# A change to a kernel

A Trainium2 kernel in raw Bass. Each change is traced through the code before it is run; then its result is given, and at the end why.

## The inputs

From the reference program:

~~~python
kernel_name = 'mk_seq_preln_d1_jaxref_r4_1ec1fd'
~~~

The reference program's inputs, by name, type and shape:

~~~text
L0_attn_u: float32 [2, 4096, 256]
L0_attn_W_in: float32 [4640, 256]
L0_attn_conv_w: float32 [4352, 4]
L0_attn_conv_b: float32 [4352]
L0_attn_z_bias: float32 [256]
L0_attn_D: float32 [32]
L0_attn_W_out: float32 [256, 256]
L0_ffn_weight: float32 [256, 256]
L0_ffn_bias: float32 [256]
L0_ffn_delta_w: float32 [256, 8]
L0_ffn_delta_act: float32 [1]
~~~

## The kernel

This version passes the check below. Parts that the changes do not touch are left out, as marked.

~~~python
from contextlib import ExitStack
import concourse.bass as bass
from concourse import mybir
ALU = mybir.AluOpType
ACT = mybir.ActivationFunctionType
F32, F16, BF16, I32 = mybir.dt.float32, mybir.dt.float16, mybir.dt.bfloat16, mybir.dt.int32
AX = mybir.AxisListType
P = 128
D = 256
KT = D // P
NH = 32
HD = D // NH
NS = 64
T = 512
Q = 64
NC = T // Q
NSUB = T // P
NP = NH // 2
TAPS = 4
HALO = 4
QUART = NH // 2 // NSUB
HT = T // 2
HX = P + HALO
QB = 32
NQB = D // QB
EPS = 1e-5
TINY = 1e-30
U_SCALE = 1024.0
W_EXP = 13
EXPONENT = 0x7F800000
MAGIC = 1.5 * 2.0 ** 22
LN2 = 0.6931471805599453
CH_B, CH_C, CH_Z, CH_A = D, D + NH * NS, D + 2 * NH * NS, 2 * D + 2 * NH * NS
PARTS = [(0, 0), (0, 1), (1, 0)]
class Steps:
    def __init__(self, sem, names, lead=0):
        self.sem, self.names, self.lead = sem, names.split(), lead
    def after(self, name, turn):
        return (turn + self.lead) * len(self.names) + self.names.index(name) + 1
# ... lines 40 to 49 stand in the diff
    NBLK = NB * BPB
    NG = NBLK * NP
    T_LAST = (NBLK - 1) * NSUB
    u_v = u.rearrange("b (n p) d -> (b n) p d", p=P)
    out_v = out.rearrange("b (n p) d -> (b n) p d", p=P)
    with ExitStack() as ctx:
        def sb(name, shape, dt=F32):
            return ctx.enter_context(nc.sbuf_tensor(name, shape, dt))
        def sem(name):
            return ctx.enter_context(nc.semaphore(name))
        wpair_d = nc.dram_tensor("wpair_d", [NP + 2, P, 2 * KT * 2 * P], F16).ap()
        par_d = nc.dram_tensor("par_d", [NP + 2, P, 10], F32).ap()
        cs_d = nc.dram_tensor("cs_d", [NBLK, NH, 3, T], BF16).ap()
        ecs_d = nc.dram_tensor("ecs_d", [NBLK, NH, T], F32).ap()
        y_d = nc.dram_tensor("y_d", [NG, P, 2 * Q], F32).ap()
        CF = sb("CF", [P, constf.shape[1]])
        CB = sb("CB", [P, 768], BF16)
        ident = CF[:, 0:128]
        selh = CF[0:NH, 128:256]
        maskj = CF[0:NH, 256:272]
        csreset = CF[0:NH, 272:272 + P]
        keep = CF[:, 272 + P:272 + P + NG]
        identb = CB[:, 0:128]
        negmask = CB[:, 128:640]
        onesb = CB[0:3, 640:768]
        WX = sb("WX", [P, 2, KT, 2, P], F16)
        WZ = sb("WZ", [P, 2, KT, 2, P], F16)
        WA = sb("WA", [P, 2, KT, 2, P], F16)
        PX = sb("PX", [P, 2, 5])
        UZ = sb("UZ", [P, 2])
        UA = sb("UA", [P, 2])
        ZB = sb("ZB", [P, 2])
        DSK = sb("DSK", [P, 2])
        WOT = sb("WOT", [P, 2, D])
        WQT = sb("WQT", [P, KT, 3, D], BF16)
        FBP = sb("FBP", [3, D], BF16)
        UT = [sb(f"UT{e}", [P, KT, 2, HALO + T], F16) for e in range(2)]
        X = [sb(f"X{e}", [P, NSUB, D]) for e in range(2)]
        WDT = [sb(f"WDT{e}", [P, NSUB, NH]) for e in range(2)]
        XS = [sb(f"XS{e}", [P, 2, T]) for e in range(2)]
        GZ = [sb(f"GZ{e}", [P, 2, T]) for e in range(2)]
        D0 = sb("D0", [P, 2 * NP, HD, NC + 1])
        SST = sb("SST", [P, NP, HD])
        POW = sb("POW", [P, 1])
        SPARE = sb("SPARE", [P, 1])
        LNA = [sb("UA_in", [P, D]), sb("XN", [P, D]), sb("STA", [P, 6]), sb("MVA", [P, 2]),
               sb("VEA", [P, 1]), sb("RSTDA", [P, 1])]
        XT = sb("XT", [P, 2, P])
        ZT = sb("ZT", [P, 2, 2, P])
        AB = sb("AB", [NH, 8, P])
        CSP = sb("CSP", [NH, 3, P], BF16)
        DM = sb("DM", [NH, NP, 2])
        UC = sb("UC", [P, D])
        YL = sb("YL", [P, 2, 2, 2, Q])
        ECS = sb("ECS", [P, 2, P])
        GT = sb("GT", [P, 2, P])
        LNC = [sb("XR", [P, D]), sb("XNC", [P, D]), sb("STC", [P, 6]), sb("MVC", [P, 2]),
               sb("VEC", [P, 1]), sb("RSTDC", [P, 1])]
        QX = sb("QX", [P, 2 * D])
        QM = sb("QM", [P, 2 * D])
        QE = sb("QE", [P, 3, 2 * NQB])
        XQ = sb("XQ", [P, D], BF16)
        XQT = sb("XQT", [P, KT, P], BF16)
        OUT = sb("OUT", [P, D])
        WP = [sb(f"WP{e}", [P, 2, KT, 2, P], F16) for e in range(2)]
        PAR = [sb(f"PAR{e}", [P, 2, 5]) for e in range(2)]
        ROWS = [sb(f"ROWS{e}", [12, T], BF16) for e in range(2)]
        ROWM = [sb(f"ROWM{e}", [12, NSUB, 2, Q], BF16) for e in range(2)]
        BC = [sb(f"BC{e}", [P, 2, T]) for e in range(2)]
        XD = [sb(f"XD{e}", [P, NSUB, 80]) for e in range(2)]
        XW = [sb(f"XW{e}", [P, NSUB, 32]) for e in range(2)]
        YSB = [sb(f"YSB{e}", [P, 2 * Q]) for e in range(2)]
        BTK = sb("BTK", [P, NSUB, P])
        TAP = [sb(f"TAP{tile}", [P, T]) for tile in range(2)]
        LM = sb("LM", [P, T])
        MM = sb("MM", [P, T])
# ... lines 126 to 136 stand in the diff
        FDA = sb("FDA", [P, 1])
        FS = sb("FS", [P, 3, 2 * NQB + 1])
        FB = sb("FB", [1, D])
        FBS = sb("FBS", [1, 3, D], BF16)
        FBR = sb("FBR", [1, 2, D])
        ps = [ctx.enter_context(nc.psum_tensor(f"ps{i}", [P, 2, 512], F32)) for i in range(4)]
        psB, psC = ps[0], ps[1]
        psS = ps[2][:, 0, :]
        psT = ps[2][:, 1, :]
        psZ = psT[:, 0:D]
        psW = psT[:, D:D + NH]
        psQ = psT[:, D + NH:D + NH + P].bitcast(BF16)
        psN = ps[3][:, 0, 0:P]
        psO = ps[3][:, 0, P:P + D]
        psD0 = ps[3][:, 0, P + D:P + D + NH]
# ... lines 152 to 167 stand in the diff
        o_act = Steps(sem("o_act"), "tanh down up")
        o_pe = Steps(sem("o_pe"), "wout wq")
        h_dve = Steps(sem("h_dve"), "halo")
        a_dve = Steps(sem("a_dve"), "stats aggr eps norm ut_low x20 x10 x00 x21 x11 x01 "
                                    "relu dt cs tail dm p1 r1 p2 r2 p3 d0", lead=1)
        a_act = Steps(sem("a_act"), "ut_high x30 x31 abs z0 z1 ez lz sig e ln wd ecs x_tok wdt", lead=1)
        a_pe = Steps(sem("a_pe"), "ut x a z x_tok wdt d0", lead=1)
        a_pool = Steps(sem("a_pool"), "rstd xs gate", lead=1)
        f_pe = Steps(sem("f_pe"), "b c", lead=2)
        f_act = Steps(sem("f_act"), "b3 b c3 c", lead=2)
        f_dve = Steps(sem("f_dve"), "b1 b c1 c", lead=2)
        f_pool = Steps(sem("f_pool"), "b xd xw c", lead=2)
        b_pe = Steps(sem("b_pe"), "b_tok n scores0 decay scores", lead=2)
        y_pe = Steps(sem("y_pe"), "y", lead=2)
        b_act = Steps(sem("b_act"), "b_tok l", lead=2)
        y_act = Steps(sem("y_act"), "y", lead=2)
        b_dve = Steps(sem("b_dve"), "carry dat scan sp save m", lead=2)
        c_dve = Steps(sem("c_dve"), "res stats aggr eps norm amax floor expo inv step xs clip bits clamp up q "
                                    "xq out", lead=1)
        c_act = Steps(sem("c_act"), "xqt", lead=1)
# ... lines 188 to 194 stand in the diff
        def run_blocks(engine, quarter, last, start=None):
            def begin(b, p):
                if start is not None:
                    start(b, p)
            begin(1, 1)
            quarter(0, 0, 0, c=False, rest=False, first=True)
            with engine.Fori(1, NSUB) as i:
                quarter(0, i, 0, c=False, rest=False)
            begin(2, 0)
            quarter(1, 0, 1, rest=False)
            with engine.Fori(1, NSUB) as i:
                quarter(1, i, 1)
            if NBLK > 4:
                with engine.Fori(0, (NBLK - 4) // 2) as k:
                    for p in range(2):
                        begin(k * 2 + 3 + p, 1 - p)
                        with engine.Fori(0, NSUB) as i:
                            quarter(k * 2 + 2 + p, i, p)
            begin(NBLK - 1, 1)
            with engine.Fori(0, NSUB) as i:
                quarter(NBLK - 2, i, 0)
            with engine.Fori(0, NSUB) as i:
                quarter(NBLK - 1, i, 1, a=False)
            last()
# ... lines 219 to 225 stand in the diff
                           allow_slow_non_contiguous=True).then_inc(ld_const, 16)
            for ct in range(2):
                heads = d_skip[ct * (P // HD):(ct + 1) * (P // HD)].rearrange("(h a b) -> h a b", a=1, b=1)
                sync.dma_start(DSK[:, ct:ct + 1], heads.broadcast_to([P // HD, HD, 1]),
                               allow_slow_non_contiguous=True).then_inc(ld_const, 16)
            sync.dma_start(WO[:, :, :], w_out.rearrange("(k p) c -> p k c", p=P)).then_inc(ld_const, 16)
            sync.dma_start(FW[:, :].rearrange("p (k c) -> p k c", k=2),
                           f_w.rearrange("(k p) c -> p k c", p=P)).then_inc(ld_const, 16)
            sync.dma_start(FDW[:, :, :], f_dw.rearrange("(k p) c -> p k c", p=P)).then_inc(ld_const, 16)
            sync.dma_start(FDA[:, :], f_da.rearrange("(a b) -> a b", a=1).broadcast_to([P, 1])).then_inc(ld_const, 16)
            sync.dma_start(FB[:, :], f_b.rearrange("(a n) -> a n", a=1)).then_inc(ld_const, 16)
            for e in range(2):
# ... lines 238 to 265 stand in the diff
            sync.wait_ge(st_w.sem, st_w.done(NP * 2))
            sync.dma_start(wpair_d[NP:NP + 2], wpair_d[0:2]).then_inc(st_w.sem, 16)
            sync.dma_start(par_d[NP:NP + 2], par_d[0:2]).then_inc(st_w.sem, 16)
            sync.wait_ge(st_w.sem, st_w.done(NP * 2 + 2))
            def load_weights(e, s, g):
                sync.wait_ge(f_pe.sem, f_pe.after("c", g - 2))
                sync.dma_start(WP[e][:, :, :, :, :].rearrange("p t k a m -> p (t k a m)"),
                               wpair_d[s]).then_inc(ld_wp[e], 16)
                sync.wait_ge(f_dve.sem, f_dve.after("c", g - 2))
                sync.dma_start(PAR[e][:, :, :].rearrange("p a b -> p (a b)"), par_d[s]).then_inc(ld_wp[e], 16)
            def load_rows_of(e, g):
                sync.wait_ge(b_pe.sem, b_pe.after("decay", g - 2))
                rows = cs_d.rearrange("n h a t -> (n h) a t")[bass.ds(g * 2, 2)]
                sync.dma_start(ROWS[e][6:12, :], rows.rearrange("h a t -> (h a) t")).then_inc(ld_rows[e], 16)
                for half in range(2):
                    sync.dma_start(ROWM[e][half * 3:half * 3 + 3, :, :, :],
                                   rows.rearrange("h a (s c l) -> c a s h l", s=NSUB, c=2)[half]
                                   ).then_inc(ld_rows[e], 16)
            def store_y(e, g):
                sync.wait_ge(y_act.sem, y_act.after("y", g))
                sync.dma_start(y_d[g], YSB[e][:, :]).then_inc(st_y[e].sem, 16)
            def load_a(t):
                src = u_v[t % (NBLK * NSUB)]
                sync.wait_ge(a_dve.sem, a_dve.after("norm", t - 1))
                sync.dma_start(LNA[0][:, :], src).then_inc(ld_u, 16)
            def store_sums(b, i, t):
                cols = bass.ds(i * P, P)
                sync.wait_ge(a_dve.sem, a_dve.after("p3", t))
                sync.dma_start(cs_d[b][:, :, cols], CSP[:, :, :]).then_inc(st_cs.sem, 16)
                sync.dma_start(ecs_d[b][:, cols], AB[:, 6, :]).then_inc(st_cs.sem, 16)
            def load_c(b, i, t):
                for e in range(2):
                    sync.wait_ge(st_y[e].sem, st_y[e].done(b * (NP // 2) + NP // 2))
                sync.wait_ge(c_pool.sem, c_pool.after("gate", t - 1))
                for ct in range(2):
                    pairs = y_d[bass.ds(b * NP + ct * (NP // 2), NP // 2)].rearrange("g (s c q) x -> s c g q x", s=NSUB, c=2)
                    for chunk in range(2):
                        sync.dma_start(YL[:, ct, chunk, :, :].rearrange("p w l -> p (w l)"),
                                       pairs[at(i), chunk].rearrange("a g q x -> (a g) q x")).then_inc(ld_y, 16)
                    heads = ecs_d[b][ct * (P // HD):(ct + 1) * (P // HD), bass.ds(i * P, P)].unsqueeze(1)
                    sync.dma_start(ECS[:, ct, :], heads.broadcast_to([P // HD, HD, P])).then_inc(ld_y, 16)
                sync.wait_ge(c_dve.sem, c_dve.after("res", t - 1))
                sync.dma_start(UC[:, :], u_v[t]).then_inc(ld_uc, 16)
            def store_c(t):
                sync.wait_ge(c_dve.sem, c_dve.after("out", t))
                sync.dma_start(out_v[t], OUT[:, :]).then_inc(st_out.sem, 16)
            def quarter(b, i, p, a=True, c=True, rest=True, first=False):
                t, j, g = b * NSUB + i, i * QUART, b * NP + i * QUART
                for s in range(QUART):
                    e = s % 2
                    if s == 0:
                        sync.wait_ge(st_cs.sem, st_cs.done((b + 1) * (NSUB * CS_DMAS)))
# ... lines 318 to 332 left out
            with sync.Fori(0, NSUB) as i:
# ... lines 334 to 341 left out
            with sync.Fori(1, NSUB) as i:
# ... lines 343 to 347 left out
            sync.wait_ge(st_out.sem, st_out.done(NBLK * NSUB))
        def norm_stats(dve, steps, turn, buffers):
            src, _, st, mv, ve, _ = buffers
            nc.vector.bn_stats(st[:, :], src[:, :]).then_inc(steps.sem, 1)
            dve.wait_ge(steps.sem, steps.after("stats", turn))
            nc.vector.memset(ve[:, :], EPS)
            nc.vector.bn_aggr(mv[:, :], st[:, :]).then_inc(steps.sem, 1)
            dve.wait_ge(steps.sem, steps.after("aggr", turn))
            nc.vector.tensor_tensor(ve[:, :], ve[:, :], mv[:, 1:2], ALU.add).then_inc(steps.sem, 1)
        def norm_apply(dve, steps, turn, buffers, root):
            src, dst, _, mv, _, rstd = buffers
            dve.wait_ge(root.sem, root.after("rstd", turn))
            nc.vector.tensor_scalar(dst[:, :], src[:, :], mv[:, 0:1], rstd[:, :], ALU.subtract, ALU.mult
                                    ).then_inc(steps.sem, 1)
        def quantise(dve, steps, turn, src, n, down, begin=True, end=True):
            def then(ins, name):
                ins.then_inc(steps.sem, 1)
                dve.wait_ge(steps.sem, steps.after(name, turn))
            q, m = QX[:, 0:n * QB], QM[:, 0:n * QB]
# ... lines 367 to 369 left out
            if begin:
                then(nc.vector.tensor_reduce(e, blocks(src), AX.X, ALU.max, apply_absolute_value=True), "amax")
                then(nc.vector.tensor_scalar(e, e, TINY, None, ALU.max), "floor")
                then(nc.vector.tensor_scalar(e.bitcast(I32), e.bitcast(I32), EXPONENT, None, ALU.bitwise_and), "expo")
                nc.vector.tensor_scalar(inv.bitcast(I32), e.bitcast(I32), -1.0, float(256 << 23),
                                        ALU.mult, ALU.add).then_inc(steps.sem, 1)
                nc.vector.tensor_scalar(step.bitcast(I32), e.bitcast(I32), float(-(2 << 23)), None, ALU.add
                                        ).then_inc(steps.sem, 1)
                dve.wait_ge(steps.sem, steps.after("inv", turn))
                spread = inv.unsqueeze(2).broadcast_to([P, n, QB])
                if down.shape[1] == 1:
                    then(nc.vector.scalar_tensor_tensor(blocks(q), blocks(src), down, spread, ALU.mult, ALU.mult), "xs")
                else:
                    dve.wait_ge(steps.sem, steps.after("step", turn))
                    then(nc.vector.tensor_tensor(inv, inv, down, ALU.mult), "inv2")
                    then(nc.vector.tensor_tensor(blocks(q), blocks(src), spread, ALU.mult), "xs")
                then(nc.vector.tensor_scalar(q, q, 6.0, -6.0, ALU.min, ALU.max), "clip")
            if end:
                then(nc.vector.tensor_scalar(m.bitcast(I32), q.bitcast(I32), EXPONENT, None, ALU.bitwise_and), "bits")
                then(nc.vector.tensor_scalar(m, m, 1.0, 4.0, ALU.max, ALU.min), "clamp")
                then(nc.vector.scalar_tensor_tensor(q, m, MAGIC, q, ALU.mult, ALU.add), "up")
                then(nc.vector.scalar_tensor_tensor(q, m, -MAGIC, q, ALU.mult, ALU.add), "q")
        def conv_taps(dve, steps, turn, tap, par, dst, names):
            for k, name in zip(reversed(range(len(names))), names):
                nc.vector.scalar_tensor_tensor(dst, tap(k), par[:, k:k + 1], dst,
                                               ALU.mult, ALU.add).then_inc(steps.sem, 1)
                if k:
                    dve.wait_ge(steps.sem, steps.after(name, turn))
        def halves(ap):
            return ap.rearrange("p (h t) -> p h t", h=2)
        def pair_tap(ps_tile):
            return lambda k: ps_tile[:, :, k + 1:k + 1 + HT]
        def x_tap(ct):
            return lambda k: psX[:, ct * HX + k + 1:ct * HX + k + 1 + P]
# ... lines 404 to 430 stand in the diff
                then(v.tensor_copy(dst[:, :, :, 0, :], t), "high")
                then(v.tensor_tensor(dst[:, :, :, 1, :], t, dst[:, :, :, 0, :], ALU.subtract), "low")
# ... lines 433 to 448 stand in the diff
            dve.wait_ge(ld_const, N_CONST * 16)
            dve.wait_ge(o_pe.sem, o_pe.after("wout", 0))
            v.tensor_copy(WOT[:, :, :], ps[1][:, 0, :].rearrange("p (a b) -> p a b", a=2)).then_inc(o_dve.sem, 1)
            dve.wait_ge(o_act.sem, o_act.after("up", 0))
            quantise(dve, o_dve, 0, FW[:, :], 2 * NQB, FS[:, 2, 0:2 * NQB])
            wq = QX[:, 0:512].rearrange("p (n q) -> p n q", q=QB)
            then(v.tensor_tensor(wq, wq, QE[:, 2, 0:2 * NQB].unsqueeze(2).broadcast_to([P, 2 * NQB, QB]),
                                 ALU.mult), "wq")
            then(v.tensor_tensor(wq, wq, FS[:, 1, 0:2 * NQB].unsqueeze(2).broadcast_to([P, 2 * NQB, QB]),
                                 ALU.mult), "wq2")
            then(v.tensor_scalar(QX[:, 0:512], QX[:, 0:512], FS[:, 1, 2 * NQB:2 * NQB + 1], None, ALU.mult), "wq3")
            dve.wait_ge(o_pe.sem, o_pe.after("wq", 0))
            t = ps[2][:, 0, :].rearrange("p (a b) -> p a b", a=2)
            r = QM[:, 0:512].rearrange("p (a b) -> p a b", a=2)
            then(v.tensor_copy(WQT[:, :, 0, :], t), "p1")
            then(v.tensor_tensor(r, t, WQT[:, :, 0, :], ALU.subtract), "r1")
            then(v.tensor_copy(WQT[:, :, 1, :], r), "p2")
            then(v.tensor_tensor(r, r, WQT[:, :, 1, :], ALU.subtract), "r2")
            then(v.tensor_copy(WQT[:, :, 2, :], r), "p3")
            then(v.tensor_copy(FBS[:, 0, :], FB[:, :]), "b1")
            then(v.tensor_tensor(FBR[:, 0, :], FB[:, :], FBS[:, 0, :], ALU.subtract), "s1")
            then(v.tensor_copy(FBS[:, 1, :], FBR[:, 0, :]), "b2")
            then(v.tensor_tensor(FBR[:, 1, :], FBR[:, 0, :], FBS[:, 1, :], ALU.subtract), "s2")
            v.tensor_copy(FBS[:, 2, :], FBR[:, 1, :]).then_inc(o_dve.sem, 1)
            dve.sem_inc(a_dve.sem, a_dve.turns(0))
            dve.sem_inc(f_dve.sem, f_dve.turns(0))
            dve.sem_inc(b_dve.sem, b_dve.turns(0))
            def conv_b(e, g):
                dve.wait_ge(f_pool.sem, f_pool.after("b", g))
                conv_taps(dve, f_dve, g, pair_tap(psB), PAR[e][:, 0, :], halves(BC[e][:, 0, :]), ("b1", "b"))
            def conv_c(e, g):
                dve.wait_ge(f_pool.sem, f_pool.after("c", g))
                conv_taps(dve, f_dve, g, pair_tap(psC), PAR[e][:, 1, :], halves(BC[e][:, 1, :]), ("c1", "c"))
            def back(e, slot, d_slot, g):
                def after(name):
                    dve.wait_ge(b_dve.sem, b_dve.after(name, g))
                v.tensor_scalar(DAT[:, :, 0], SST[:, slot, :], keep[:, at(g)], None, ALU.mult).then_inc(b_dve.sem, 1)
# ... lines 486 to 491 left out
                v.tensor_tensor_scan(SC[:, :, :].rearrange("n p c -> n (p c)"),
                                     D0[:, d_slot, :, :].rearrange("n p c -> n (p c)"),
# ... lines 494 to 501 left out
                v.tensor_copy(SST[:, slot, :], SC[:, :, NC]).then_inc(b_dve.sem, 1)
# ... lines 503 to 505 left out
            def halo(b, p):
                dve.wait_ge(a_dve.sem, a_dve.after("ut_low", b * NSUB - 1))
                dve.wait_ge(f_pe.sem, f_pe.after("c", b * NP - NP - 1))
                v.tensor_scalar(UT[p][:, :, :, 0:HALO], UT[1 - p][:, :, :, T:T + HALO], keep[:, at(b * NP)], None,
                                ALU.mult).then_inc(h_dve.sem, 1)
            def a_then(t):
                def then(ins, name):
                    ins.then_inc(a_dve.sem, 1)
                    dve.wait_ge(a_dve.sem, a_dve.after(name, t))
# ... lines 515 to 518 left out
            def a_low(p, i, t):
                dve.wait_ge(a_pe.sem, a_pe.after("ut", t))
                dve.wait_ge(a_act.sem, a_act.after("ut_high", t))
                cols = bass.ds(i * P + HALO, P)
                v.scalar_tensor_tensor(UT[p][:, :, 1, cols], psU.rearrange("p (k t) -> p k t", k=KT), U_SCALE,
                                       UT[p][:, :, 0, cols], ALU.mult, ALU.subtract).then_inc(a_dve.sem, 1)
            def a_conv(t, ct):
                dve.wait_ge(a_act.sem, a_act.after("abs", t))
                conv_taps(dve, a_dve, t, x_tap(ct), PX[:, ct, :], XT[:, ct, :],
                          (f"x2{ct}", f"x1{ct}", f"x0{ct}"))
            def a_sums(t):
# ... lines 530 to 532 left out
                then(v.tensor_scalar(AB[:, 0, :], psA, UA[0:NH, 0:1], 0.0, ALU.mult, ALU.max), "relu")
# ... lines 534 to 537 left out
                v.tensor_tensor(AB[:, 7, :].rearrange("h (c l) -> h c l", l=Q),
                                cs[:, :, Q - 1:Q].broadcast_to([NH, 2, Q]), cs,
                                ALU.subtract).then_inc(a_dve.sem, 1)
            def a_parts(t):
                then = a_then(t)
                dve.wait_ge(st_cs.sem, st_cs.done(t * CS_DMAS))
# ... lines 544 to 548 left out
            def a_chunks(t):
                dve.wait_ge(a_act.sem, a_act.after("ecs", t))
                ends = AB[:, 6, :].rearrange("h (a c l) -> h a c l", a=1, l=Q)[:, :, :, Q - 1]
                v.tensor_tensor(DM[:, :, :], ends.broadcast_to([NH, NP, 2]),
                                maskj.unsqueeze(2).broadcast_to([NH, NP, 2]), ALU.mult
                                ).then_inc(a_dve.sem, 1)
            def a_d0(p, i, t):
                dve.wait_ge(a_pe.sem, a_pe.after("d0", t))
                d = psD0.rearrange("n (j a c) -> n j a c", a=1, c=2)
                chunks = bass.ds(i * 2 + 1, 2)
                if p:
                    v.tensor_scalar(D0[:, 0:1, :, chunks], d[:, NP - 1:NP].broadcast_to([P, 1, HD, 2]),
                                    1.0, None, ALU.mult)
                    i = v.tensor_scalar(D0[:, NP + 1:2 * NP, :, chunks], d[:, 0:NP - 1].broadcast_to([P, NP - 1, HD, 2]),
                                        1.0, None, ALU.mult)
                else:
                    i = v.tensor_scalar(D0[:, 1:NP + 1, :, chunks], d.broadcast_to([P, NP, HD, 2]),
# ... lines 566 to 577 left out
            def c_round(t):
                quantise(dve, c_dve, t, LNC[1][:, :], NQB, FS[:, 2, 2 * NQB:2 * NQB + 1], begin=False)
                v.tensor_tensor(XQ[:, :].rearrange("p (n q) -> p n q", q=QB),
                                QX[:, 0:D].rearrange("p (n q) -> p n q", q=QB),
                                QE[:, 2, 0:NQB].unsqueeze(2).broadcast_to([P, NQB, QB]), ALU.mult
                                ).then_inc(c_dve.sem, 1)
            def c_out(t):
                dve.wait_ge(c_pe.sem, c_pe.after("ffn", t))
                dve.wait_ge(st_out.sem, st_out.done(t))
                v.tensor_tensor(OUT[:, :], psO, LNC[0][:, :], ALU.add).then_inc(c_dve.sem, 1)
            def quarter(b, i, p, a=True, c=True, rest=True, first=False):
                t, j, g = b * NSUB + i, i * QUART, b * NP + i * QUART
                ta, tc, tr = t + NSUB, t - NSUB, t - NSUB - 1
                for s in range(QUART):
                    e = s % 2
                    conv_b(e, g + s)
# ... lines 594 to 603 left out
                    if not (first and s == 0):
                        back(1 - e, j + s, j + s + p * NP, g + s - 1)
# ... lines 606 to 622 left out
            with dve.Fori(0, NSUB) as i:
# ... lines 624 to 633 left out
            with dve.Fori(0, NSUB + 1) as i:
# ... lines 635 to 640 left out
        def _(pool):
            g_ = nc.gpsimd
            pool.wait_ge(ld_const, N_CONST * 16)
            g_.memset(POW[:], -0.5).then_inc(zeroed, 1)
            pool.sem_inc(f_pool.sem, f_pool.turns(0))
            pool.sem_inc(a_pool.sem, a_pool.turns(0))
            pool.sem_inc(c_pool.sem, c_pool.turns(0))
# ... lines 648 to 652 left out
            def operands(e, p, j, g):
                pool.wait_ge(y_pe.sem, y_pe.after("y", g - 2))
                for half in range(2):
                    rows = slice(half * Q, (half + 1) * Q)
                    xd = XD[e][rows, :, :].rearrange("p s (h x) -> p s h x", h=2)
                    i = g_.tensor_copy(xd[:, :, :, half * 16:half * 16 + HD],
                                       X[p][rows, :, bass.ds(j * 16, 16)].rearrange("p s (h q) -> p s h q", q=HD))
                i.then_inc(f_pool.sem, 1)
                for half in range(2):
                    rows = slice(half * Q, (half + 1) * Q)
                    i = g_.tensor_tensor(
                        XW[e][rows, :, half * 16:half * 16 + 16].rearrange("p s (h q) -> p s h q", q=HD),
                        X[p][rows, :, bass.ds(j * 16, 16)].rearrange("p s (h q) -> p s h q", q=HD),
                        WDT[p][rows, :, bass.ds(j * 2, 2)].unsqueeze(3).broadcast_to([Q, NSUB, 2, HD]), ALU.mult)
                i.then_inc(f_pool.sem, 1)
            def root(waits, dst, steps, t):
                pool.wait_ge(waits.sem, waits.after("eps", t))
                g_.tensor_tensor(dst[5][:, :], dst[4][:, :], POW[:, :], ALU.pow).then_inc(steps.sem, 1)
            def a_gate(p, i, t):
                cols = bass.ds(i * P, P)
# ... lines 673 to 675 left out
                g_.tensor_tensor(XS[p][:, :, cols], XT[:, :, :], DSK[:, :].unsqueeze(2).broadcast_to([P, 2, P]),
# ... lines 677 to 691 left out
            def c_gate(p, i, t):
                cols = bass.ds(i * P, P)
                c_then(g_.tensor_tensor(GT[:, :, :], GT[:, :, :], XS[p][:, :, cols], ALU.add), "yx", t)
                c_then(g_.tensor_tensor(GT[:, :, :], GT[:, :, :], GZ[p][:, :, cols], ALU.mult), "gate", t)
            def quarter(b, i, p, a=True, c=True, rest=True, first=False):
                t, j, g = b * NSUB + i, i * QUART, b * NP + i * QUART
# ... lines 698 to 719 left out
            with pool.Fori(0, NSUB) as i:
# ... lines 721 to 723 left out
            with pool.Fori(0, NSUB) as i:
# ... lines 725 to 730 left out
        def _(act):
            a_ = nc.scalar
            act.wait_ge(ld_const, N_CONST * 16)
            a_.activation(FS[:, 0, 0:2 * NQB], FDW[:, :, :].rearrange("p a b -> p (a b)"), ACT.Tanh, scale=4.0)
            a_.activation(FS[:, 0, 2 * NQB:], FDA[:, :], ACT.Tanh, scale=4.0).then_inc(o_act.sem, 1)
            act.wait_ge(o_act.sem, o_act.after("tanh", 0))
            a_.activation(FS[:, 2, :], FS[:, 0, :], ACT.Exp, scale=-0.5 * LN2).then_inc(o_act.sem, 1)
            a_.activation(FS[:, 1, :], FS[:, 0, :], ACT.Exp, scale=0.5 * LN2).then_inc(o_act.sem, 1)
            a_.preload_act_table_set("natural_log_exp_and_others")
            act.sem_inc(a_act.sem, a_act.turns(0))
            act.sem_inc(f_act.sem, f_act.turns(0))
            act.sem_inc(b_act.sem, b_act.turns(0))
            act.sem_inc(y_act.sem, y_act.turns(0))
            act.sem_inc(c_act.sem, c_act.turns(0))
            def conv_begin(tap, par, dst):
                return a_.activation(dst, tap(3), ACT.Identity, bias=par[:, 4:5], scale=par[:, 3:4])
            def conv_start(e, g, tile):
# ... lines 748 to 752 left out
                a_.activation(halves(TAP[tile][:, :]), pair_tap(t)(2), ACT.Copy, scale=PAR[e][:, tile, 2:3]
# ... lines 754 to 761 left out
            def outputs(e, h, g):
                act.wait_ge(y_pe.sem, y_pe.after("y", g))
                act.wait_ge(st_y[e].sem, st_y[e].done(h))
                a_.activation(YSB[e][:, :], psS[:, 0:P], ACT.Copy).then_inc(y_act.sem, 1)
            def a_high(p, i, t):
                act.wait_ge(a_pe.sem, a_pe.after("ut", t))
                a_.activation(UT[p][:, :, 0, bass.ds(i * P + HALO, P)], psU.rearrange("p (k t) -> p k t", k=KT),
                              ACT.Copy, scale=U_SCALE).then_inc(a_act.sem, 1)
            def a_begin(t):
                act.wait_ge(a_pool.sem, a_pool.after("gate", t - 1))
                act.wait_ge(a_pe.sem, a_pe.after("a", t))
                for ct in range(2):
                    conv_begin(x_tap(ct), PX[:, ct, :], XT[:, ct, :]).then_inc(a_act.sem, 1)
                a_.activation(AB[:, 1, :], psA, ACT.Abs, scale=UA[0:NH, 0:1]).then_inc(a_act.sem, 1)
                act.wait_ge(a_pe.sem, a_pe.after("z", t))
                for ct in range(2):
                    a_.activation(ZT[:, 0, ct, :], psZ[:, ct * P:(ct + 1) * P], ACT.Identity, bias=ZB[:, ct:ct + 1],
                                  scale=UZ[:, ct:ct + 1]).then_inc(a_act.sem, 1)
            def a_exps(t):
                def then(ins, name):
                    ins.then_inc(a_act.sem, 1)
                    act.wait_ge(a_act.sem, a_act.after(name, t))
                act.wait_ge(a_act.sem, a_act.after("z1", t))
                then(a_.activation(ZT[:, 1, :, :], ZT[:, 0, :, :], ACT.Exp, scale=-1.0), "ez")
                then(a_.activation(ZT[:, 1, :, :], ZT[:, 1, :, :], ACT.Ln, bias=1.0), "lz")
                a_.activation(ZT[:, 1, :, :], ZT[:, 1, :, :], ACT.Exp, scale=-1.0).then_inc(a_act.sem, 1)
                then(a_.activation(AB[:, 2, :], AB[:, 1, :], ACT.Exp, scale=-1.0), "e")
                a_.activation(AB[:, 3, :], AB[:, 2, :], ACT.Ln, bias=1.0).then_inc(a_act.sem, 1)
            def a_decays(t):
                act.wait_ge(a_dve.sem, a_dve.after("tail", t))
                a_.activation(AB[:, 1, :], AB[:, 7, :], ACT.Exp).then_inc(a_act.sem, 1)
                act.wait_ge(st_cs.sem, st_cs.done(t * CS_DMAS))
                a_.activation(AB[:, 6, :], AB[:, 5, :], ACT.Exp).then_inc(a_act.sem, 1)
            def a_tokens(p, i, t):
                act.wait_ge(a_pe.sem, a_pe.after("wdt", t))
                a_.activation(X[p][:, bass.ds(i, 1), :], psZ.unsqueeze(1), ACT.Copy).then_inc(a_act.sem, 1)
                a_.activation(WDT[p][:, bass.ds(i, 1), :], psW.unsqueeze(1), ACT.Copy).then_inc(a_act.sem, 1)
# ... lines 799 to 801 left out
            def quarter(b, i, p, a=True, c=True, rest=True, first=False):
                t, g, h = b * NSUB + i, b * NP + i * QUART, b * (NP // 2) + i * (QUART // 2)
# ... lines 804 to 823 left out
                        a_tokens(1 - p, i, ta)
                    if s == 2 and rest:
                        c_tokens(tr)
            with act.Fori(0, NSUB) as i:
                a_high(0, i, i)
                a_begin(i)
                a_exps(i)
                a_decays(i)
                a_tokens(0, i, i)
            def last():
                outputs(0, NG // 2 - 1, NG - 2)
                b_tokens(NG - 1)
                decays(NG - 1)
                outputs(1, NG // 2 - 1, NG - 1)
            run_blocks(act, quarter, last)
            with act.Fori(0, NSUB + 1) as i:
                c_tokens(i + (T_LAST - 1))
        @blk.tensor
        def _(pe):
            mm = nc.tensor.matmul
            pe.wait_ge(ld_const, N_CONST * 16)
            def transpose(dst, src, idt=None):
                k = src.shape[0]
                return nc.tensor.transpose(dst, src, (ident if idt is None else idt)[0:k, 0:k])
            def transpose_rows(turn):
                pe.wait_ge(w_dve.sem, w_dve.after("scaled", turn))
                for tile in range(2):
                    for k in range(KT):
                        o = (tile * KT + k) * P
                        i = transpose(ps[0][:, 0, o:o + P], QX[:, o:o + P])
                i.then_inc(w_pe.sem, 1)
            for k in range(KT):
                for ct in range(2):
                    i = transpose(ps[1][:, 0, ct * D + k * P:ct * D + (k + 1) * P], WO[:, k, ct * P:(ct + 1) * P])
# ... lines 858 to 864 stand in the diff
                for k in range(KT):
                    i = transpose(ps[2][:, 0, k * D + ot * P:k * D + (ot + 1) * P],
                                  QX[:, ot * D + k * P:ot * D + (k + 1) * P])
            i.then_inc(o_pe.sem, 1)
            pe.sem_inc(f_pe.sem, f_pe.turns(0))
            pe.sem_inc(b_pe.sem, b_pe.turns(0))
            pe.sem_inc(y_pe.sem, y_pe.turns(0))
            pe.sem_inc(a_pe.sem, a_pe.turns(0))
            pe.sem_inc(c_pe.sem, c_pe.turns(0))
            pe.wait_ge(ld_fb, 48)
            pe.wait_ge(o_dve.sem, o_dve.after("b3", 0))
            def products(dst, w, utp, cols):
                n = 0
                for k in range(KT):
                    for wp, up in PARTS:
                        i = mm(dst, w[:, k, wp, :], utp[:, k, up, cols], start=n == 0, stop=n == KT * len(PARTS) - 1)
                        n += 1
                return i
            def project(ps_tile, w, p, middle=None):
                for half in range(2):
                    if half and middle is not None:
                        middle()
                    i = products(ps_tile[:, half, 0:HALO + HT], w, UT[p], slice(half * HT, half * HT + HALO + HT))
                return i
            def project_b(e, p, h, g):
                pe.wait_ge(ld_wp[e], (h + 1) * (WP_DMAS * 16))
                pe.wait_ge(f_dve.sem, f_dve.after("b", g - 1))
                project(psB, WP[e][:, 0], p).then_inc(f_pe.sem, 1)
            def project_c(e, p, g):
                pe.wait_ge(f_dve.sem, f_dve.after("c", g - 1))
                project(psC, WP[e][:, 1], p,
                        lambda: pe.wait_ge(y_act.sem, y_act.after("y", g - 2))).then_inc(f_pe.sem, 1)
            def scores(e, h):
                for sub in range(NSUB):
# ... lines 899 to 942 left out
            def a_transpose(t):
                pe.wait_ge(a_dve.sem, a_dve.after("norm", t))
                for k in range(KT):
                    i = transpose(psU[:, k * P:(k + 1) * P], LNA[1][:, k * P:(k + 1) * P])
                i.then_inc(a_pe.sem, 1)
            def a_project(p, i, t, g):
                pe.wait_ge(a_act.sem, a_act.after("ut_high", t))
                pe.wait_ge(a_dve.sem, a_dve.after("ut_low", t))
                for ct in range(2):
                    x = products(psX[:, ct * HX:(ct + 1) * HX], WX[:, ct], UT[p], bass.ds(i * P, HX))
                x.then_inc(a_pe.sem, 1)
                products(psA, WA[:, 0, :, :, 0:NH], UT[p], bass.ds(i * P + HALO, P)).then_inc(a_pe.sem, 1)
# ... lines 955 to 958 left out
                for ct in range(2):
                    x = products(psZ[:, ct * P:(ct + 1) * P], WZ[:, ct], UT[p], bass.ds(i * P + HALO, P))
# ... lines 961 to 978 left out
            def c_transpose(t):
                pe.wait_ge(c_act.sem, c_act.after("xqt", t - 1))
                pe.wait_ge(c_dve.sem, c_dve.after("xq", t))
                for k in range(KT):
                    i = transpose(psQ[:, k * P:(k + 1) * P], XQ[:, k * P:(k + 1) * P], identb)
                i.then_inc(c_pe.sem, 1)
            def c_linear(t):
                pe.wait_ge(c_act.sem, c_act.after("xqt", t))
                mm(psO, onesb, FBP[:, :], start=True, stop=False)
                for k in range(KT):
                    for part in range(3):
                        i = mm(psO, XQT[:, k, :], WQT[:, k, part, :], start=False,
                               stop=k == KT - 1 and part == 2)
# ... lines 992 to 994 left out
            def quarter(b, i, p, a=True, c=True, rest=True, first=False):
                t, g, h = b * NSUB + i, b * NP + i * QUART, b * (NP // 2) + i * (QUART // 2)
# ... lines 997 to 1060 left out
            with pe.Fori(0, NSUB) as i:
# ... lines 1062 to 1066 left out
            with pe.Fori(0, NSUB + 1) as i:
# ... lines 1068 to 1073 left out
def constants(n_batch, length):
    import numpy as np
    n_pairs = n_batch * (length // T) * NP
    cf = np.zeros((P, 272 + P + n_pairs), np.float32)
    cf[:, 0:128] = np.eye(P)
    head = np.arange(NH)[:, None]
    cf[0:NH, 128:256] = head % 2 == np.arange(P)[None, :] // NS
    cf[0:NH, 256:272] = head // 2 == np.arange(NP)[None, :]
    cf[0:NH, 272:272 + P] = np.arange(P) % Q != 0
    cf[:, 272 + P:] = np.arange(n_pairs) // NP % (length // T) != 0
# ... lines 1084 to 1094 left out
def kernel(**inputs):
# ... lines 1096 to 1110 left out
    out = nc.dram_tensor("out_0", [n_batch, length, D], F32, kind="ExternalOutput").ap()
# ... lines 1112 to 1114 left out
~~~

## The check

Each version is built for the chip and then run in the instruction-level simulator with its race detector on. The run must end, and the outputs must be finite and agree with the reference within bounds. A version can fail by a data race, a semaphore race, a deadlock, NaN or inf, wrong values, a read of memory that it has not written, or a refusal by the build. The simulator fills memory that was never written with NaN and refuses most reads of bytes that still belong to an earlier tile.

## Change 1, to the kernel above

~~~diff
--- before.py
+++ after.py
@@ -40,10 +40,10 @@
     def turns(self, n):
         return (n + self.lead) * len(self.names)
 class Dmas:
-    def __init__(self, sem):
-        self.sem = sem
+    def __init__(self, sem, lead=1):
+        self.sem, self.lead = sem, lead
     def done(self, n):
-        return n * 16 + 16
+        return n * 16 + self.lead * 16
 def build(nc, u, w_in, conv_w, conv_b, z_bias, d_skip, w_out, f_w, f_b, f_dw, f_da, constf, constb, out):
     NB, L, _ = u.shape
     BPB = L // T
@@ -126,11 +126,11 @@
         DAT = sb("DAT", [P, HD, NC + 1])
         SC = sb("SC", [P, HD, NC + 1])
         SP = [sb(f"SP{e}", [P, NSUB, 96]) for e in range(2)]
-        WR = sb("WR", [P, 2, D])
-        CWR = sb("CWR", [P, 2, 5])
+        WR = [sb(f"WR{e}", [P, 2, D]) for e in range(2)]
+        CWR = [sb(f"CWR{e}", [P, 2, 5]) for e in range(2)]
         WS = sb("WS", [P, 4, 2])
-        WHL = sb("WHL", [P, 2, KT, 2, P], F16)
-        WPAR = sb("WPAR", [P, 2, 5])
+        WHL = [sb(f"WHL{e}", [P, 2, KT, 2, P], F16) for e in range(2)]
+        WPAR = [sb(f"WPAR{e}", [P, 2, 5]) for e in range(2)]
         WO = sb("WO", [P, 2, D])
         FW = sb("FW", [P, 2 * D])
         FDW = sb("FDW", [P, 2, NQB])
@@ -152,16 +152,17 @@
         psU = ps[3][:, 1, 0:D]
         psX = ps[3][:, 1, 0:2 * HX]
         psA = ps[3][0:NH, 1, 2 * HX:2 * HX + P]
-        ld_const, ld_w, ld_fb = sem("ld_const"), sem("ld_w"), sem("ld_fb")
+        ld_const, ld_fb = sem("ld_const"), sem("ld_fb")
+        ld_w = [sem("ld_w0"), sem("ld_w1")]
         ld_u, ld_uc = sem("ld_u"), sem("ld_uc")
-        st_w, st_cs, st_out = Dmas(sem("st_w")), Dmas(sem("st_cs")), Dmas(sem("st_out"))
+        st_w, st_cs, st_out = Dmas(sem("st_w"), lead=3), Dmas(sem("st_cs")), Dmas(sem("st_out"))
         st_y = [Dmas(sem("st_y0")), Dmas(sem("st_y1"))]
         ld_wp = [sem("ld_wp0"), sem("ld_wp1")]
         ld_rows = [sem("ld_rows0"), sem("ld_rows1")]
         ld_y = sem("ld_y")
         WP_DMAS, ROW_DMAS, Y_DMAS, CS_DMAS = 2, 3, 6, 2
         zeroed = sem("zeroed")
-        w_dve = Steps(sem("w_dve"), "max floor expo scale undo scaled high low cw par", lead=1)
+        w_dve = Steps(sem("w_dve"), "max floor expo scale undo scaled high low cw par", lead=2)
         w_pe = Steps(sem("w_pe"), "transposed")
         o_dve = Steps(sem("o_dve"), "wout amax floor expo inv step inv2 xs clip bits clamp up q wq wq2 wq3 "
                                     "p1 r1 p2 r2 p3 b1 s1 b2 s2 b3")
@@ -188,7 +189,6 @@
         c_pe = Steps(sem("c_pe"), "proj xqt ffn", lead=1)
         c_pool = Steps(sem("c_pool"), "yo yd yx gate rstd", lead=1)
         blk = ctx.enter_context(nc.Block())
-        WTURNS = NP + 3
         N_CONST = 2 + 1 + 2 + 5 + 4
         def at(i):
             return bass.ds(i, 1)
@@ -219,7 +219,7 @@
         @blk.sync
         def _(sync):
             for dmas in (st_w, st_out, st_cs, *st_y):
-                sync.sem_inc(dmas.sem, 16)
+                sync.sem_inc(dmas.sem, dmas.done(0))
             sync.dma_start(CF[:, :], constf).then_inc(ld_const, 16)
             sync.dma_start(CB[:, :], constb[:, 0:768]).then_inc(ld_const, 16)
             sync.dma_start(ZB[:, :], z_bias.rearrange("(c p) -> p c", p=P),
@@ -238,28 +238,38 @@
                 sync.dma_start(ROWS[e][0:6, :], constb[0:6, 768:768 + T]).then_inc(ld_const, 16)
                 sync.dma_start(ROWM[e][6:12, :, :, :].rearrange("r s h l -> r (s h l)"),
                                constb[6:12, 768 + T:768 + 2 * T]).then_inc(ld_const, 16)
-            def load_rows(base0, base1, turn):
-                sync.wait_ge(w_dve.sem, w_dve.turns(turn))
+            def load_rows(e, base0, base1, turn):
+                sync.wait_ge(w_dve.sem, w_dve.turns(turn - 1))
                 for tile, rows in enumerate((base0, base1)):
-                    sync.dma_start(WR[:, tile, :], w_in[rows]).then_inc(ld_w, 16)
-            def load_conv(base0, base1):
+                    sync.dma_start(WR[e][:, tile, :], w_in[rows]).then_inc(ld_w[e], 16)
+            def load_conv(e, base0, base1):
                 for tile, rows in enumerate((base0, base1)):
-                    sync.dma_start(CWR[:, tile, 0:4], conv_w[rows]).then_inc(ld_w, 16)
-                    sync.dma_start(CWR[:, tile, 4:5],
-                                   conv_b[rows].rearrange("(p a) -> p a", a=1)).then_inc(ld_w, 16)
+                    sync.dma_start(CWR[e][:, tile, 0:4], conv_w[rows]).then_inc(ld_w[e], 16)
+                    sync.dma_start(CWR[e][:, tile, 4:5],
+                                   conv_b[rows].rearrange("(p a) -> p a", a=1)).then_inc(ld_w[e], 16)
+            def load_pair(e, j):
+                b_rows, c_rows = bass.ds(j * P + CH_B, P), bass.ds(j * P + CH_C, P)
+                load_rows(e, b_rows, c_rows, j)
+                load_conv(e, b_rows, c_rows)
+            def store_pair(e, j):
+                sync.wait_ge(w_dve.sem, w_dve.after("par", j))
+                sync.dma_start(wpair_d[j], WHL[e][:, :, :, :, :].rearrange("p t k a m -> p (t k a m)")
+                               ).then_inc(st_w.sem, 16)
+                sync.dma_start(par_d[j], WPAR[e][:, :, :].rearrange("p a b -> p (a b)")).then_inc(st_w.sem, 16)
             sync.wait_ge(zeroed, 2)
-            with sync.Fori(0, NP) as j:
-                b_rows, c_rows = bass.ds(j * P + CH_B, P), bass.ds(j * P + CH_C, P)
-                load_rows(b_rows, c_rows, j)
-                load_conv(b_rows, c_rows)
-                sync.wait_ge(w_dve.sem, w_dve.after("par", j))
-                sync.dma_start(wpair_d[j], WHL[:, :, :, :, :].rearrange("p t k a m -> p (t k a m)")).then_inc(st_w.sem, 16)
-                sync.dma_start(par_d[j], WPAR[:, :, :].rearrange("p a b -> p (a b)")).then_inc(st_w.sem, 16)
-            load_rows(slice(0, P), slice(P, 2 * P), NP)
-            load_conv(slice(0, P), slice(P, 2 * P))
-            load_rows(slice(CH_Z, CH_Z + P), slice(CH_Z + P, CH_Z + 2 * P), NP + 1)
-            sync.wait_ge(w_dve.sem, w_dve.turns(NP + 2))
-            sync.dma_start(WR[0:NH, 0, :], w_in[CH_A:CH_A + NH]).then_inc(ld_w, 16)
+            load_pair(0, 0)
+            load_pair(1, 1)
+            with sync.Fori(0, NP // 2 - 1) as k:
+                for e in range(2):
+                    store_pair(e, k * 2 + e)
+                    load_pair(e, k * 2 + e + 2)
+            store_pair(0, NP - 2)
+            load_rows(0, slice(0, P), slice(P, 2 * P), NP)
+            load_conv(0, slice(0, P), slice(P, 2 * P))
+            store_pair(1, NP - 1)
+            load_rows(1, slice(CH_Z, CH_Z + P), slice(CH_Z + P, CH_Z + 2 * P), NP + 1)
+            sync.wait_ge(w_dve.sem, w_dve.turns(NP + 1))
+            sync.dma_start(WR[0][0:NH, 0, :], w_in[CH_A:CH_A + NH]).then_inc(ld_w[0], 16)
             sync.wait_ge(o_dve.sem, o_dve.after("b3", 0))
             for i in range(3):
                 sync.dma_start(FBP[i:i + 1, :], FBS[:, i, :]).then_inc(ld_fb, 16)
@@ -404,27 +414,27 @@
         @blk.vector
         def _(dve):
             v = nc.vector
-            for t in (*UT, SST, D0, WR):
+            for t in (*UT, SST, D0, *WR):
                 v.memset(t[:], 0.0)
             for t in (*XD, *XW, SP[0]):
                 v.memset(t[:], 0.0)
             v.memset(SP[1][:], 0.0).then_inc(zeroed, 1)
             dve.sem_inc(w_dve.sem, w_dve.turns(0))
             dve.sem_inc(c_dve.sem, c_dve.turns(0))
-            def prepare(turn, loads, dst, undo, par):
+            def prepare(e, turn, loads, dst, undo, par):
                 def then(ins, name):
                     ins.then_inc(w_dve.sem, 1)
                     dve.wait_ge(w_dve.sem, w_dve.after(name, turn))
-                dve.wait_ge(ld_w, loads)
+                dve.wait_ge(ld_w[e], loads)
                 amax, rs = WS[:, 0, :], WS[:, 1, :]
-                then(v.tensor_reduce(amax, WR[:, :, :], AX.X, ALU.max, apply_absolute_value=True), "max")
+                then(v.tensor_reduce(amax, WR[e][:, :, :], AX.X, ALU.max, apply_absolute_value=True), "max")
                 then(v.tensor_scalar(amax, amax, TINY, None, ALU.max), "floor")
                 then(v.tensor_scalar(amax.bitcast(I32), amax.bitcast(I32), EXPONENT, None, ALU.bitwise_and), "expo")
                 then(v.tensor_scalar(rs.bitcast(I32), amax.bitcast(I32), -1.0, float((254 + W_EXP) << 23),
                                      ALU.mult, ALU.add), "scale")
                 then(v.tensor_scalar(undo.bitcast(I32), amax.bitcast(I32), float(-((W_EXP + 10) << 23)), None,
                                      ALU.add), "undo")
-                then(v.tensor_tensor(QX[:, 0:512].rearrange("p (a b) -> p a b", a=2), WR[:, :, :],
+                then(v.tensor_tensor(QX[:, 0:512].rearrange("p (a b) -> p a b", a=2), WR[e][:, :, :],
                                      rs.unsqueeze(2).broadcast_to([P, 2, D]), ALU.mult), "scaled")
                 dve.wait_ge(w_pe.sem, w_pe.after("transposed", turn))
                 t = ps[0][:, 0, :].rearrange("p (t k m) -> p t k m", t=2, k=KT)
@@ -433,16 +443,18 @@
                 if par is None:
                     dve.sem_inc(w_dve.sem, 2)
                 else:
-                    v.tensor_tensor(par[:, :, 0:4], CWR[:, :, 0:4], undo.unsqueeze(2).broadcast_to([P, 2, 4]),
+                    v.tensor_tensor(par[:, :, 0:4], CWR[e][:, :, 0:4], undo.unsqueeze(2).broadcast_to([P, 2, 4]),
                                     ALU.mult).then_inc(w_dve.sem, 1)
-                    v.tensor_copy(par[:, :, 4], CWR[:, :, 4]).then_inc(w_dve.sem, 1)
+                    v.tensor_copy(par[:, :, 4], CWR[e][:, :, 4]).then_inc(w_dve.sem, 1)
             dve.wait_ge(zeroed, 2)
-            with dve.Fori(0, NP) as j:
-                dve.wait_ge(st_w.sem, st_w.done(j * 2))
-                prepare(j, j * 96 + 96, WHL, WS[:, 2, :], WPAR)
-            prepare(NP, NP * 96 + 96, WX, WS[:, 2, :], PX)
-            prepare(NP + 1, NP * 96 + 96 + 32, WZ, UZ[:, :], None)
-            prepare(NP + 2, NP * 96 + 96 + 48, WA, UA[:, :], None)
+            with dve.Fori(0, NP // 2) as k:
+                for e in range(2):
+                    j = k * 2 + e
+                    dve.wait_ge(st_w.sem, st_w.done(j * 2 - 2))
+                    prepare(e, j, k * 96 + 96, WHL[e], WS[:, 2, :], WPAR[e])
+            prepare(0, NP, NP * 48 + 96, WX, WS[:, 2, :], PX)
+            prepare(1, NP + 1, NP * 48 + 32, WZ, UZ[:, :], None)
+            prepare(0, NP + 2, NP * 48 + 96 + 16, WA, UA[:, :], None)
             def then(ins, name):
                 ins.then_inc(o_dve.sem, 1)
                 dve.wait_ge(o_dve.sem, o_dve.after(name, 0))
@@ -858,7 +870,7 @@
             i.then_inc(o_pe.sem, 1)
             with pe.Fori(0, NP) as j:
                 transpose_rows(j)
-            for turn in range(NP, WTURNS):
+            for turn in range(NP, NP + 3):
                 transpose_rows(turn)
             pe.wait_ge(o_dve.sem, o_dve.after("wq3", 0))
             for ot in range(2):
~~~

### Trace

1. The hunks in order.
   - `Dmas` gains `lead`, so `done(n)` is `n*16 + lead*16`.
   - `WR`, `CWR`, `WHL` and `WPAR` become pairs.
   - `ld_w` becomes two semaphores. `st_w` stays one `Dmas`, now `lead=3`. `w_dve` goes from `lead=1` to `lead=2`.
   - `WTURNS` goes.
   - The initial `sem_inc` becomes `dmas.done(0)`.
   - Sync gets `load_pair` and `store_pair`, software-pipelined by one turn.
   - `prepare` takes `e`, and the DVE loop runs `NP // 2` trips of two turns with new counts.
   - PE's range is `range(NP, NP + 3)`.

2. Space. `WR` adds 2048 bytes per partition, `WHL` adds 2*2*2*128*2 = 2048, and `CWR` and `WPAR` add 40 each: about 4.1 KiB. The printed buffers come to somewhat over 100 KiB against roughly 208 usable. This fits.

3. `w_dve` counts. There are ten names, so `turns(n)` = (n+2)*10 and the DVE starts the semaphore at `turns(0)` = 20. `load_rows` waits `turns(turn - 1)` = (turn+1)*10.
   - Turn 0 needs 10 and turn 1 needs 20. Both are met at the start.
   - Turn 2 needs 30, which is the last step of turn 0, the previous user of slot 0.
   - Turn NP = 16 needs 170, the end of turn 14. Turn 17 needs 180, the end of turn 15.
   - The last load waits `turns(NP + 1)` = 190, the end of turn 16, before it overwrites `WR[0][0:NH, 0, :]`.
   
   Each slot is therefore free when reloaded. `CWR` is loaded after the same wait, and its readers carry the `cw` and `par` increments.

4. First contents. The DVE memsets `*WR` before the `SP[1]` memset that raises `zeroed`, and sync waits `zeroed` at 2 before any load of `WR`. Turn 18 reads all of `WR[0]` with only 32 rows fresh; the others still hold turn 16's finite rows, and those rows were written.

5. `ld_w` counts. Each slot receives six DMAs per pair, 96.
   - Trip k waits `k * 96 + 96`. The next load into that slot is issued only after the turn ends, so the wait covers everything issued on that semaphore.
   - Turn 16 waits 16*48+96 = 864 = 8*96 + 96.
   - Turn 17 waits 768+32 = 800 on `ld_w[1]`, which has had eight pairs and two row loads.
   - Turn 18 waits 880 = 864 + 16.
   
   Every count is the full total issued at that moment, so the split semaphores are exact.

6. `st_w` values. The start is `done(0)` = 48. The DVE waits `st_w.done(j * 2 - 2)`.
   - j=0 needs 16 and j=1 needs 48. Both are met at once.
   - j=2 needs 80 = 48 + 32, intended as the two stores of pair 0, which read `WHL[0]` and `WPAR[0]`.
   - j=15 needs 48 + 28*16 = 496, pairs 0 to 13.
   
   The arithmetic names the right number of stores. Sync's later waits, `done(NP * 2)` = 560 and `done(NP * 2 + 2)` = 592, cover all stores issued by then.

7. Can other stores supply the 80 that turn 2 awaits? Sync issues `store_pair(0, 0)` after `w_dve` reaches `after("par", 0)` = 30, then `load_pair(0, 2)`, which needs 30 also. It then issues `store_pair(1, 1)` after `after("par", 1)` = 40. The DVE raises 40 at the end of turn 1, before it reaches the turn 2 wait. No sync line in between waits on `st_w`. Pair 0's two stores and pair 1's two stores can thus all be in flight on the one semaphore while the DVE waits for 80.

8. Does something hold pair 1's stores back until pair 0's have landed? The only `st_w` wait on the path to 40 is the DVE's at j=1, which asks for 48, the initial value. Sync's own waits concern `w_dve`. The load of `WR[0]` does not follow from pair 0's stores either. Nothing orders pair 0's completion before pair 1's issue.

9. Does issue on one queue help? The Trainium skill's DMA page says completion is not FIFO per issuing engine. It also says that with two DMAs in flight on one semaphore, a wait meant for the earlier one can be filled by the later one's early increments. Here some of the 32 may come from the early increments of `wpair_d[1]` and `par_d[1]`, while `wpair_d[0]` is still reading `WHL[0]`. The same page's remedy is one semaphore per in-flight slot. `ld_w` and `st_y` are split that way; `st_w` is not.

10. Middle and last trips. At general j the DVE needs 2(j-1) stores, while pair j-1's two stores may already be issued. Turn j-1's `st_w` wait guarantees only pairs up to j-3. For j=15, pairs 13 and 14 are both possibly in flight while 496 is awaited. The ambiguity recurs on every turn from 2 to 15. In the old form the DVE waited `done(j * 2)`, all stores issued so far, which was unambiguous; the slack of one turn brings in the fault.

11. Consequence of an early pass. The turn 2 `high` copy into `WHL[0]`, and the `cw` multiply into `WPAR[0]`, would overwrite bytes that pair 0's store still reads. That is a data race behind the semaphore race. The ambiguous wait comes first and rests on the printed ordering alone.

12. Remaining places.
   - PE: `transpose_rows` waits `w_dve.after("scaled", turn)` and increments `w_pe`, whose lead is unchanged. Turn j+1's `scaled` follows turn j's `low`, so `ps[0]` and `QX` stay protected.
   - No cycle appears: load 2 needs turn 0, turn 2 needs store 0, and store 0 needs turn 0.
   - `par is None` still adds the two missing counts by `sem_inc`.
   - The other `Dmas` keep lead 1, so their initial 16 is the same.

13. Forecast. The buffers, row counts and turn counts are consistent, and no hang or build refusal shows. The first fault is the shared `st_w` semaphore: the wait at j=2 for 80 can be met by increments of pair 1's stores. A race detector should report that as a semaphore race, with the `WHL[0]` overwrite as its consequence.

Verdict before the run: it fails with a semaphore race (chance of passing: 12 in 100).

### Result

The version failed with a semaphore race.

~~~text
SemaphoreRace: DVE (I-14623) waits for semaphore $106 st_w >= 80, which can be met by SP (I-104) (incremented it to 64), SP (I-109) (incremented it to 80) and also by SP (I-109) (incremented it to 80), SP (I-152) (incremented it to 96): on hardware the wait may pass after either.
~~~

## Trying a fix

Steps 7 and 9 found this fault. By issue order SP I-104 and I-109 are pair 0's stores (64, 80) and I-152 is pair 1's first (96), so DVE's 80 on `st_w` can omit I-104. The repair needs one store semaphore per slot.

~~~diff
--- before.py
+++ after.py
@@ -156,5 +156,6 @@
         ld_w = [sem("ld_w0"), sem("ld_w1")]
         ld_u, ld_uc = sem("ld_u"), sem("ld_uc")
-        st_w, st_cs, st_out = Dmas(sem("st_w"), lead=3), Dmas(sem("st_cs")), Dmas(sem("st_out"))
+        st_w = [Dmas(sem("st_w0")), Dmas(sem("st_w1"))]
+        st_cs, st_out = Dmas(sem("st_cs")), Dmas(sem("st_out"))
         st_y = [Dmas(sem("st_y0")), Dmas(sem("st_y1"))]
         ld_wp = [sem("ld_wp0"), sem("ld_wp1")]
@@ -219,5 +220,5 @@
         @blk.sync
         def _(sync):
-            for dmas in (st_w, st_out, st_cs, *st_y):
+            for dmas in (*st_w, st_out, st_cs, *st_y):
                 sync.sem_inc(dmas.sem, dmas.done(0))
             sync.dma_start(CF[:, :], constf).then_inc(ld_const, 16)
@@ -255,6 +256,6 @@
                 sync.wait_ge(w_dve.sem, w_dve.after("par", j))
                 sync.dma_start(wpair_d[j], WHL[e][:, :, :, :, :].rearrange("p t k a m -> p (t k a m)")
-                               ).then_inc(st_w.sem, 16)
-                sync.dma_start(par_d[j], WPAR[e][:, :, :].rearrange("p a b -> p (a b)")).then_inc(st_w.sem, 16)
+                               ).then_inc(st_w[e].sem, 16)
+                sync.dma_start(par_d[j], WPAR[e][:, :, :].rearrange("p a b -> p (a b)")).then_inc(st_w[e].sem, 16)
             sync.wait_ge(zeroed, 2)
             load_pair(0, 0)
@@ -274,8 +275,9 @@
             for i in range(3):
                 sync.dma_start(FBP[i:i + 1, :], FBS[:, i, :]).then_inc(ld_fb, 16)
-            sync.wait_ge(st_w.sem, st_w.done(NP * 2))
-            sync.dma_start(wpair_d[NP:NP + 2], wpair_d[0:2]).then_inc(st_w.sem, 16)
-            sync.dma_start(par_d[NP:NP + 2], par_d[0:2]).then_inc(st_w.sem, 16)
-            sync.wait_ge(st_w.sem, st_w.done(NP * 2 + 2))
+            for e in range(2):
+                sync.wait_ge(st_w[e].sem, st_w[e].done(NP))
+            sync.dma_start(wpair_d[NP:NP + 2], wpair_d[0:2]).then_inc(st_w[0].sem, 16)
+            sync.dma_start(par_d[NP:NP + 2], par_d[0:2]).then_inc(st_w[0].sem, 16)
+            sync.wait_ge(st_w[0].sem, st_w[0].done(NP + 2))
             def load_weights(e, s, g):
                 sync.wait_ge(f_pe.sem, f_pe.after("c", g - 2))
@@ -451,5 +453,5 @@
                 for e in range(2):
                     j = k * 2 + e
-                    dve.wait_ge(st_w.sem, st_w.done(j * 2 - 2))
+                    dve.wait_ge(st_w[e].sem, st_w[e].done(k * 2))
                     prepare(e, j, k * 96 + 96, WHL[e], WS[:, 2, :], WPAR[e])
             prepare(0, NP, NP * 48 + 96, WX, WS[:, 2, :], PX)
~~~

Each slot starts at 16 and trip k awaits 32k + 16, every store issued on that slot; its next store follows that turn's `par`. Sync's closing waits are 272 on both and 304 on slot 0 after the DRAM copies. One more semaphore is used. The remaining risk is a left-out use of `st_w` or a fault the first one hid; the printed counts show neither. Chance of passing: 87 in 100.

The patched version passed the check.

The run confirms that the split semaphores satisfy the check; the patched version was not run on a chip. The patch cures the fault: each wait on `st_w[e]` now counts every store issued on that slot so far, and the other slot's stores stay free to overlap. `st_w` gives up `lead=3`, so the `lead` parameter of `Dmas` has no caller left on the printed lines. No hunk was tested alone.

## Why change 1 failed

The deciding rule is the Trainium skill's, on its DMA page: completion is not FIFO per issuing engine, and DMAs in flight on one semaphore can fill each other's count. Before the change the DVE waited `done(j * 2)`, all stores issued so far, and the next pair's stores waited for that turn's `par`.

A chip could be harmed: an early pass lets the DVE overwrite `WHL[0]` under a store. That corruption was not run.

The trace in hindsight. Steps 7 to 9 decided it, and the message confirms step 6's 80.

Step 8 is false at "The only `st_w` wait on the path to 40 is the DVE's at j=1": j=0's wait for 16 is on it as well; both are met by the starting 48.

Step 10 is false at "Turn j-1's `st_w` wait guarantees only pairs up to j-3": once turn j-1 is turn 2 or later, that wait is itself ambiguous, so it guarantees no such thing. At j=4, turn 3 awaits 112, which pair 2's stores can help reach.

The first result settles the ambiguity at turn 2. Step 11's overwrite was not reported. The patched version gives it no opening.

To carry over. When a wait on a DMA semaphore leaves out increments that share the semaphore, check that each of these is ordered after the wait or after the increments that the wait counts. One that is ordered after neither can fill the count, and then the count does not identify which DMA landed. A semaphore per slot, or a wait for every DMA issued so far, removes the doubt.
